# A change to a kernel

A Trainium2 kernel in raw Bass. Each change is traced through the code before it is run; then its result is given, and at the end why.

## The inputs

From the reference program:

~~~python
kernel_name = 'mk_xattn_ffn_d2_seqx_r4_a54dd8'
~~~

The reference program's inputs, by name, type and shape:

~~~text
x: float32 [32, 100, 256]
ctx_1024: float32 [32, 361, 256]
L0_xattn_Wq: float32 [256, 256]
L0_xattn_bq: float32 [256]
L0_xattn_Wk: float32 [256, 256]
L0_xattn_bk: float32 [256]
L0_xattn_Wv: float32 [256, 256]
L0_xattn_bv: float32 [256]
L0_xattn_Wo: float32 [256, 256]
L0_xattn_bo: float32 [256]
L0_ffn_centroids: float32 [8, 256]
L0_ffn_w1: float32 [8, 256, 1024]
L0_ffn_b1: float32 [8, 1024]
L0_ffn_w2: float32 [8, 1024, 256]
L0_ffn_b2: float32 [8, 256]
L0_ffn_gamma: float32 [8, 256]
L0_ffn_beta: float32 [8, 256]
L1_xattn_Wq: float32 [256, 512]
L1_xattn_Wk: float32 [256, 512]
L1_xattn_Wv: float32 [256, 512]
L1_xattn_Wo: float32 [512, 256]
L1_xattn_bo: float32 [256]
L1_ffn_gate_w: float32 [32, 256]
L1_ffn_expert_gate: float32 [32, 128, 256]
L1_ffn_expert_up: float32 [32, 128, 256]
L1_ffn_expert_down: float32 [32, 256, 128]
L1_ffn_shared_gate_w: float32 [128, 256]
L1_ffn_shared_up_w: float32 [128, 256]
L1_ffn_shared_down_w: float32 [256, 128]
~~~

## The kernel

This version passes the check below. Parts that the changes do not touch are left out, as marked.

~~~python
from contextlib import ExitStack
import concourse.bass as bass
from concourse import mybir
F32 = mybir.dt.float32
F32R = mybir.dt.float32r
I32 = mybir.dt.int32
ALU = mybir.AluOpType
ACT = mybir.ActivationFunctionType
AX = mybir.AxisListType
ds = bass.ds
P = 128
NB, S, D = 32, 100, 256
NK = 361
# ... lines 14 to 16 left out
DC = D // P
T = NB * S
E0, F0, FC = 8, 1024, 8
SLOT_TILE = 256
SLOT_SHIFT = 8
N_ST = (T + E0 * (SLOT_TILE - 1)) // SLOT_TILE
SLOTS = N_ST * SLOT_TILE
E1, G1, GE = 32, 8, 4
TOP_G, TOP_K = 4, 8
TT = T // P
EPS = 1e-5
# ... lines 28 to 40 left out
        ins = nc.tensor.matmul(out, x, y, start=first and n == 0, stop=last and n == len(parts) - 1)
    return ins
class Memory:
    in_use = []
    def __init__(self, nc, ctx, stage):
        self.nc, self.ctx, self.stage = nc, ctx, stage
    def sb(self, name, shape, dt=F32):
        return self.ctx.enter_context(self.nc.sbuf_tensor(f"{self.stage}_{name}", shape, dt))
    def ps(self, name, shape=(P, 512)):
        return self.ctx.enter_context(self.nc.psum_tensor(f"{self.stage}_{name}", list(shape), F32))
    def sem(self, name):
        handle = self.nc.alloc_semaphore(name=f"{self.stage}_{name}")
        Memory.in_use.append(handle)
        return handle
# ... lines 55 to 58 left out
def queries_block(nc, lvl, x, q_t, ident, nch, wq_dram, bq_dram, scale, x_dram, q_dram, stats, ident_dram):
    G = 4
    with ExitStack() as ctx:
        m = Memory(nc, ctx, f"q{lvl}")
        wq = m.sb("wq", [P, DC, nch * P])
        bq = m.sb("bq", [P, nch])
        mv = m.sb("mv", [S, NB, 2])
        sd = m.sb("sd", [S, NB])
        rstd = m.sb("rstd", [S, NB])
        xn = [m.sb(f"xn{j}", [S, D]) for j in range(2)]
        xg = [m.sb(f"xg{j}", [P, DC, G * S]) for j in range(2)]
        if q_dram is not None:
            one = m.sb("one", [P, 1])
            q_g = [m.sb(f"q_g{j}", [P, nch, G * S]) for j in range(2)]
            q_s = [[m.sb(f"q_s{j}_{i}", [P, nch, G * S], F32R) for i in range(2)] for j in range(2)]
            q_high, q_low = m.sem("q_high"), m.sem("q_low")
# ... lines 75 to 77 left out
        loaded, stats_done, var_ready, sd_ready, xn_ready, t_done, t_evac, q_done, q_evac = (
            m.sem(n) for n in ("loaded", "stats_done", "var_ready", "sd_ready", "xn_ready",
                               "t_done", "t_evac", "q_done", "q_evac"))
# ... lines 81 to 83 left out
        block = ctx.enter_context(nc.Block())
# ... lines 85 to 106 left out
        def _(pool):
            if q_dram is None:
                return
            nc.gpsimd.memset(one[:, :], 1.0).then_inc(q_low, 1)
            def split(g, half, gp):
                if isinstance(g, int) and g == 0:
                    pool.wait_ge(q_low, 1)
                pool.wait_ge(q_evac, g * nch + nch)
                if not isinstance(g, int) or g >= 2:
                    pool.wait_ge(q_stored[gp], half * 32)
                nc.gpsimd.tensor_tensor(q_s[gp][0][:, :, :], q_g[gp][:, :, :],
                                        one[:, :].unsqueeze(2).to_broadcast([P, nch, G * S]),
                                        ALU.mult).then_inc(q_high, 1)
                pool.wait_ge(q_high, g + 1)
                nc.gpsimd.tensor_tensor(q_s[gp][1][:, :, :], q_g[gp][:, :, :], q_s[gp][0][:, :, :].bitcast(F32),
                                        ALU.subtract).then_inc(q_low, 1)
            peeled(nc.gpsimd, NB // G, split)
        @block.vector
        def _(dve):
# ... lines 126 to 146 left out
            def evacuate(g, half, gp):
                if q_dram is not None and (not isinstance(g, int) or g >= 2):
                    dve.wait_ge(q_low, g)
                for c in range(nch):
                    dve.wait_ge(q_done, g * nch + c + 1)
                    bank = ps_q[(gp * nch + c) % 4]
# ... lines 153 to 166 left out
        def _(act):
            act.wait_ge(var_ready, 1)
            nc.scalar.activation(sd[:, :], sd[:, :], ACT.Sqrt).then_inc(sd_ready, 1)
            def group(g, half, gp):
                if not isinstance(g, int) or g >= 2:
                    act.wait_ge(q_done, (g - 1) * nch)
                for k in range(G):
                    act.wait_ge(t_done, g * G + k + 1)
                    nc.scalar.copy(xg[gp][:, :, k * S:(k + 1) * S],
                                   ps_t[k % 2][:, 0:DC * S].rearrange("p (c s) -> p c s", c=DC)).then_inc(t_evac, 1)
            peeled(nc.scalar, NB // G, group)
        @block.tensor
        def _(pe):
            def project(g, half, gp):
# ... lines 181 to 183 left out
                for c in range(nch):
                    bank = ps_q[(gp * nch + c) % 4]
# ... lines 186 to 203 left out
def attention0_block(nc, x, ident, ctx_dram, wk_dram, wv_dram, wo_dram, bk_dram, bv_dram, bo_dram, q_dram,
                     stats):
    H, PAIRS, DK, VN = 16, 8, 16, 32
# ... lines 207 to 210 left out
    with ExitStack() as ctx:
        m = Memory(nc, ctx, "a0")
        two, three, four = range(2), range(3), range(4)
# ... lines 214 to 255 left out
        block = ctx.enter_context(nc.Block())
        def exists(b):
            return 0 <= b < NB
# ... lines 259 to 295 left out
        def _(pool):
# ... lines 297 to 301 left out
            def split_ctx(b):
                pool.wait_ge(ctx_high, b + 1)
                nc.gpsimd.tensor_tensor(ctx_s[b % 3][1][:, :, :], ctx_t[b % 2][:, :, :],
                                        ctx_s[b % 3][0][:, :, :].bitcast(F32), ALU.subtract).then_inc(ctx_low, 1)
# ... lines 306 to 345 left out
        def _(dve):
# ... lines 347 to 369 left out
            def split_max(b, half):
# ... lines 371 to 374 left out
                at = slice(half * PAIRS, (half + 1) * PAIRS)
# ... lines 376 to 399 left out
            def statistics(b):
                dve.wait_ge(x_ready, b + 1)
                nc.vector.bn_stats(stats[:, b, :], x[:, b, :])
# ... lines 403 to 418 left out
        def _(act):
            act.wait_ge(wk_loaded, 16)
            nc.scalar.copy(wk_s[0][:, :, :], wk_raw[:, :, :]).then_inc(w_high, 1)
            def split_ctx(b):
                act.wait_ge(ctx_loaded[b % 2], 16 * (b // 2 + 1))
                if b >= 3:
                    act.wait_ge(v_done, KC * (b - 2))
                nc.scalar.copy(ctx_s[b % 3][0][:, :, :], ctx_t[b % 2][:, :, :]).then_inc(ctx_high, 1)
# ... lines 427 to 458 left out
            def evacuate_v(b, kc):
# ... lines 460 to 462 left out
                rows = min(P, NK - kc * P)
# ... lines 464 to 486 left out
        def _(pe):
# ... lines 488 to 495 left out
            def project_v(b, kc):
                rows = min(P, NK - kc * P)
# ... lines 498 to 529 left out
            def weighted(b, g):
# ... lines 531 to 535 left out
                for kc in range(KC):
                    rows = min(P, NK - kc * P)
                    for j in four:
                        at = kc * 2 * S + j % 2 * S
# ... lines 540 to 549 left out
            def transpose_out(b):
                pe.wait_ge(o_ready, b + 1)
                rows = o_row[:, :, :].rearrange("p h d -> p (h d)")
# ... lines 553 to 570 left out
            for b in range(-2, NB + 1):
                for s in range(PAIRS):
# ... lines 573 to 599 left out
                    if s == 2 and exists(b - 1):
                        pe.wait_ge(*side_free)
                        unstack(b - 1)
                        side_free = (o_ready, b)
                    if s == 5 and exists(b - 1):
                        pe.wait_ge(*side_free)
                        transpose_out(b - 1)
                        side_free = (ot_ready, b)
                    if s == 7 and exists(b - 1):
# ... lines 609 to 618 stand in the diff
        w_raw = m.sb("w_raw", [P, DC, NCH * P])
        wk_s = [m.sb(f"wk_s{i}", [P, DC, NCH * P], F32R) for i in two]
        wv_s = [m.sb(f"wv_s{i}", [P, DC, NCH * P], F32R) for i in two]
        wo = m.sb("wo", [P, NCH, D])
        bo = m.sb("bo", [S, D])
        ctx_t = [m.sb(f"ctx{j}", [P, DC, NKE]) for j in two]
# ... lines 625 to 630 stand in the diff
        v = [m.sb(f"v{j}", [P, KC, NCH * P]) for j in two]
        neg_max = m.sb("neg_max", [S, 2, H])
        row_sum = m.sb("row_sum", [S, 2, H])
        row_inv = m.sb("row_inv", [S, 2, H])
        prob = [m.sb(f"prob{j}", [S, NKP]) for j in range(6)]
        prob_t = [m.sb(f"prob_t{j}", [P, KC * S]) for j in range(4)]
        o_t = m.sb("o_t", [P, NCH, S])
        ps_s = [m.ps(f"ps_s{j}") for j in three]
        ps_p = [m.ps(f"ps_p{j}") for j in two]
        ps_v = m.ps("ps_v")
# ... lines 641 to 651 stand in the diff
        CLEARED = 10
        block = ctx.enter_context(nc.Block())
        def exists(b):
# ... lines 655 to 660 stand in the diff
        def _(sp):
            def load_ctx(b):
                sp.dma_start(ctx_t[b % 2][:, :, 0:NK], ctx_dram[b]).then_inc(ctx_loaded[b % 2], 16)
# ... lines 664 to 678 stand in the diff
            sp.dma_start(wo[:, :, :], wo_dram).then_inc(loaded, 16)
            sp.dma_start(bo[:, :], bo_dram.partition_broadcast(S)).then_inc(loaded, 16)
            sp.wait_ge(w_low, 1)
            sp.dma_start(w_raw[:, :, :], wv_dram).then_inc(wv_loaded, 16)
            for b in range(-1, NB):
                if exists(b + 1):
                    swap_q(b + 1)
                if exists(b + 3) and b + 3 >= 2:
                    sp.wait_ge(ctx_low, b + 2)
                    load_ctx(b + 3)
                for c in range(NCH):
                    if exists(b + 1):
                        stack_k(b + 1, c)
        @block.gpsimd
        def _(pool):
            for j in two:
                nc.gpsimd.memset(ql[j][:, :, :].bitcast(F32), 0.0).then_inc(cleared, 1)
            def split_ctx(b):
                pool.wait_ge(ctx_high, b + 1)
                nc.gpsimd.tensor_tensor(ctx_s[b % 2][1][:, :, :], ctx_t[b % 2][:, :, :],
                                        ctx_s[b % 2][0][:, :, :].bitcast(F32), ALU.subtract).then_inc(ctx_low, 1)
            def split_w(w_s, n):
                pool.wait_ge(w_high, n + 1)
# ... lines 702 to 716 stand in the diff
                nc.gpsimd.tensor_scalar(prob[n % 6][:, 0:NK], prob[n % 6][:, 0:NK], row_inv[:, b % 2, h:h + 1], None,
# ... lines 718 to 734 stand in the diff
                        split_ctx(b + 2)
        @block.vector
        def _(dve):
            for j in two:
# ... lines 739 to 742 left out
            def reduce(n):
                b, h = n // H, n % H
# ... lines 745 to 747 left out
            def invert(n):
                b, h = n // H, n % H
                dve.wait_ge(p_ready, n + 1)
                if n >= 2 * H:
                    dve.wait_ge(n_ready, n - 2 * H + 1)
                nc.vector.reciprocal(row_inv[:, b % 2, h:h + 1], row_sum[:, b % 2, h:h + 1]).then_inc(inv_ready, 1)
            def copy_transposed(n):
                dve.wait_ge(t_done, n + 1)
# ... lines 756 to 761 stand in the diff
                    dve.wait_ge(k_stacked[(b - 1) % 2], STACKED * ((b - 1) // 2 + 1))
                nc.vector.tensor_tensor(kl[:, c, :], ps_x[c % 2][:, 0:NKE], ks[b % 2][:, c, 0, :].bitcast(F32),
                                        ALU.subtract).then_inc(k_low, 1)
            def evacuate_v(b, kc):
                dve.wait_ge(v_done, KC * b + kc + 1)
                if b >= 2 and kc == 0:
                    dve.wait_ge(pv_done, 4 * (b - 1))
                rows = min(P, NK - kc * P)
                nc.vector.tensor_copy(v[b % 2][0:rows, kc, :], ps_x[(kc + 1) % 2][0:rows, 0:NCH * P]).then_inc(v_ready, 1)
            def add_out(b):
# ... lines 772 to 778 stand in the diff
                        reduce(n)
                    if h == 0 and exists(b):
                        evacuate_v(b, 2)
                    if 1 <= h <= NCH and exists(b + 1):
                        k_lower(b + 1, h - 1)
                    if head_exists(n - 1):
# ... lines 785 to 790 stand in the diff
                        evacuate_v(b + 1, h - 6)
        @block.scalar
        def _(act):
            def split_w(w_s, sem):
                act.wait_ge(sem, 16)
                nc.scalar.copy(w_s[0][:, :, :], w_raw[:, :, :]).then_inc(w_high, 1)
            def split_ctx(b):
                act.wait_ge(ctx_loaded[b % 2], 16 * (b // 2 + 1))
                if b >= 2:
                    act.wait_ge(v_done, KC * (b - 1))
                nc.scalar.copy(ctx_s[b % 2][0][:, :, :], ctx_t[b % 2][:, :, :]).then_inc(ctx_high, 1)
            def probs(n):
                b, h = n // H, n % H
                act.wait_ge(max_ready, n + 1)
                if n >= 6:
                    act.wait_ge(t_done, n - 5)
                if n >= 2 * H:
                    act.wait_ge(inv_ready, n - 2 * H + 1)
                nc.scalar.activation(prob[n % 6][:, 0:NK], ps_s[n % 3][0:S, 0:NK], ACT.Exp, bias=neg_max[:, b % 2, h:h + 1],
                                     accum_out=row_sum[:, b % 2, h:h + 1]).then_inc(p_ready, 1)
            def k_upper(b, c):
                act.wait_ge(k_done, NCH * b + c + 1)
                if b >= 2 and c == 0:
                    act.wait_ge(s_done, (b - 1) * H)
# ... lines 815 to 826 stand in the diff
                nc.scalar.copy(halves(qh[b % 2])[rows, :, j, :], q_sw[b % 2][rows, :, :]).then_inc(q_high, 1)
            def copy_out(b):
                act.wait_ge(pv_done, 4 * b + 4)
                if b >= 1:
                    act.wait_ge(out_done, b)
                nc.scalar.copy(o_t[:, :, :].rearrange("p c s -> p (c s)"), ps_v[:, 0:NCH * S]).then_inc(o_ready, 1)
            split_w(wk_s, wk_loaded)
# ... lines 834 to 840 stand in the diff
                        k_upper(b + 1, h - 1)
                    if head_exists(n):
                        probs(n)
                    if h == 0 and exists(b + 1):
# ... lines 845 to 847 left out
                    if h == 4 and exists(b + 2):
                        split_ctx(b + 2)
# ... lines 850 to 852 left out
        def _(pe):
            def scores(n):
                b, h = n // H, n % H
                if h == 0:
                    pe.wait_ge(k_stacked[b % 2], STACKED * (b // 2 + 1))
                    pe.wait_ge(q_low, 2 * b + 2)
                    pe.wait_ge(q_high, 4 * b + 4)
                if n >= 3:
                    pe.wait_ge(p_ready, n - 2)
                for i, q in enumerate((qh, ql)):
# ... lines 863 to 872 stand in the diff
                ins.then_inc(t_done, 1)
            def weighted(n):
                b, p = n // H, n % H // 2
                if p == 0:
                    pe.wait_ge(v_ready, KC * (b + 1))
                    if b >= 1:
                        pe.wait_ge(o_ready, b)
                pe.wait_ge(t_ready, n + 2)
                for kc in range(KC):
                    rows = min(P, NK - kc * P)
                    for j in two:
                        ins = nc.tensor.matmul(ps_v[64 * j:64 * j + DK, p * S:(p + 1) * S],
                                               v[b % 2][0:rows, kc, (2 * p + j) * DK:(2 * p + j + 1) * DK],
                                               prob_t[(n + j) % 4][0:rows, kc * S:(kc + 1) * S],
                                               start=(kc == 0), stop=(kc == KC - 1))
                ins.then_inc(pv_done, 1)
            def project_k(b, c):
# ... lines 890 to 895 left out
                elif c >= 2:
                    pe.wait_ge(k_low, NCH * b + c - 1)
# ... lines 898 to 901 left out
            def project_out(b):
                pe.wait_ge(o_ready, b + 1)
                if exists(b + 2):
                    pe.wait_ge(k_low, NCH * (b + 2) + 3)
                for c in range(NCH):
                    ins = nc.tensor.matmul(ps_x[0][0:S, 0:D], o_t[:, c, :], wo[:, c, :], start=(c == 0),
                                           stop=(c == NCH - 1))
                ins.then_inc(out_done, 1)
            def project_v(b, kc):
                if kc == 0:
                    pe.wait_ge(k_low, NCH * b + 4)
                elif kc == 1:
                    pe.wait_ge(k_low, NCH * b + 3)
                    if b >= 2:
                        pe.wait_ge(x_ready, b - 1)
                else:
                    pe.wait_ge(v_ready, KC * b + 1)
                rows = min(P, NK - kc * P)
                for k in range(DC):
                    ins = split_product(nc, ps_x[(kc + 1) % 2][0:rows, 0:NCH * P],
                                        [t[:, k, kc * P:kc * P + rows] for t in ctx_s[b % 2]],
# ... lines 923 to 935 stand in the diff
                        weighted(n - PV_LAG)
                    if h < NCH and exists(b + 1):
                        project_k(b + 1, h)
                    if h == 4 and exists(b - 1):
# ... lines 940 to 942 left out
def variances(nc, dve, n, stats, mv, sd, stats_done, stats_before, var_ready):
    for b in range(n):
        last = nc.vector.bn_aggr(mv[:, b, :], stats[:, b, :])
    last.then_inc(stats_done, 1)
    dve.wait_ge(stats_done, stats_before + 1)
    nc.vector.tensor_scalar_add(sd[:, :], mv[:, :, 1], EPS).then_inc(var_ready, 1)
class ExpertWeights:
    def __init__(self, nc, ctx, tile_expert, w1_dram, w2_dram):
        m = Memory(nc, ctx, "w0")
        self.nc, self.tile_expert, self.w1_dram, self.w2_dram = nc, tile_expert, w1_dram, w2_dram
        two = range(2)
# ... lines 954 to 957 left out
        self.w_high, self.w_low = m.sem("w_high"), m.sem("w_low")
        self.w1_loaded = [m.sem(f"w1_loaded{j}") for j in two]
        self.w2_loaded = [m.sem(f"w2_loaded{j}") for j in two]
# ... lines 961 to 972 left out
    def high_parts(self, weight, parts):
        for w, high in zip(self.pieces(weight), self.pieces(parts[0])):
            self.nc.scalar.copy(high, w).then_inc(self.w_high, 1)
    def low_parts(self, engine, tensor_tensor, count, weight, parts):
        for i, (w, high, low) in enumerate(zip(self.pieces(weight), self.pieces(parts[0]), self.pieces(parts[1]))):
            engine.wait_ge(self.w_high, count + i + 1)
            tensor_tensor(low, w, high.bitcast(F32), ALU.subtract).then_inc(self.w_low, 1)
def route_block(nc, weights, x, stats, alpha, slot, tile_expert, ident, xs_dram, cent_dram, tri_dram, prio_dram, starts_dram):
    G = 4
    NG = NB // G
    with ExitStack() as ctx:
# ... lines 984 to 994 left out
        mv = m.sb("mv", [S, NB, 2])
        sd = m.sb("sd", [S, NB])
        rstd = m.sb("rstd", [S, NB])
# ... lines 998 to 1002 left out
        before = m.sb("before", [S, E0, NB])
# ... lines 1004 to 1020 left out
        block = ctx.enter_context(nc.Block())
# ... lines 1022 to 1029 left out
        def _(sp):
            sp.dma_start(cent[:, :, :], cent_dram).then_inc(loaded, 16)
            sp.dma_start(tri[:, :], tri_dram).then_inc(loaded, 16)
            sp.dma_start(prio[:, :], prio_dram.partition_broadcast(S)).then_inc(loaded, 16)
            sp.dma_start(starts[:, :], starts_dram.rearrange("(o n) -> o n", o=1)).then_inc(loaded, 16)
            sp.wait_ge(zero_set, 1)
            zv = xs_dram.rearrange("(q p r) d -> q p (r d)", q=4, p=P)
            for k in range(4):
                sp.dma_start(zv[k], zero[:, :, :].rearrange("p r d -> p (r d)")).then_inc(zeroed, 16)
            sp.wait_ge(slot_ready, 1)
            e = weights.expert(0)
            weights.load_w1(e, 0)
            weights.load_w2(e, 0)
            weights.load_w1(weights.expert(1), 1)
        @block.gpsimd
        def _(pool):
            nc.gpsimd.memset(zero[:, :, :], 0.0).then_inc(zero_set, 1)
            def add_f(g, half, p):
                pool.wait_ge(f_ready, g * G + G)
                nc.gpsimd.tensor_tensor(some(x, g), some(x, g), some(f, g), ALU.add).then_inc(x_ready, 1)
            unrolled(add_f)
            pool.wait_ge(zeroed, 64)
            pool.wait_ge(slot_ready, 1)
            for b in range(NB):
                pool.wait_ge(xh_ready, b + 1)
                nc.gpsimd.indirect_dma_start(
                    out=xs_dram, out_offset=bass.IndirectOffsetOnAxis(ap=slot[:, b:b + 1], axis=0),
                    in_=f[:, b, :], in_offset=None, bounds_check=SLOTS - 1).then_inc(scattered, 16)
            pool.wait_ge(scattered, 16 * NB)
# ... lines 1059 to 1205 left out
def experts0_block(nc, weights, ident, xs_dram, ys_dram, affine_dram, b2_dram):
    H2 = SLOT_TILE // P
    UG = FC // 4
    with ExitStack() as ctx:
        m = Memory(nc, ctx, "e0")
        two = range(2)
# ... lines 1212 to 1224 left out
        (t_done, h_ready, u_done, hid_ready, hid_high, hid_low, y_done, y_ready) = (
            m.sem(n) for n in ("t_done", "h_ready", "u_done", "hid_ready", "hid_high", "hid_low",
                               "y_done", "y_ready"))
# ... lines 1228 to 1230 left out
        block = ctx.enter_context(nc.Block())
        def later(j, n):
            return not isinstance(j, int) or j >= n
        def exists(j):
            return not isinstance(j, int) or j < N_ST
# ... lines 1236 to 1275 left out
        def _(pool):
            def tile(j, half, p):
                if exists(j + 1):
                    weights.low_parts(pool, nc.gpsimd.tensor_tensor, j * 4 + 6, w2[1 - p], w2_s[1 - p])
                if exists(j + 2):
                    weights.low_parts(pool, nc.gpsimd.tensor_tensor, j * 4 + 8, w1[p], w1_s[p])
                pool.wait_ge(y_ready, (j + 1) * H2)
                pool.dma_start(ys_dram[ds(j * SLOT_TILE, SLOT_TILE), :].rearrange("(s p) d -> p s d", p=P),
                               y[p][:, :, :]).then_inc(stored[p], 16)
            peeled(nc.gpsimd, N_ST, tile)
            for p in two:
                pool.wait_ge(stored[p], 16 * N_ST // 2)
# ... lines 1288 to 1329 left out
        def _(act):
            def split(j, half, p, which):
                weight, parts, loaded = ((w1[p], w1_s[p], w1_loaded[p]), (w2[p], w2_s[p], w2_loaded[p]))[which]
# ... lines 1333 to 1359 left out
        def _(pe):
            def transposes(j, half, p):
# ... lines 1362 to 1368 left out
                ins.then_inc(t_done, 1)
# ... lines 1370 to 1395 left out
                if exists(j + 2):
                    transposes(j + 2, half + 1, p)
                down(j, p)
            transposes(0, 0, 0)
# ... lines 1400 to 1433 stand in the diff
    with ExitStack() as ctx:
        m = Memory(nc, ctx, "tk")
        gate = m.sb("gate", [P, DC, E1])
        lower = m.sb("lower", [P, G1 * G1])
        stats = m.sb("stats", [P, TT, 6])
        mv = m.sb("mv", [P, TT, 2])
        sd = m.sb("sd", [P, TT])
        rstd = m.sb("rstd", [P, TT])
        xn = [m.sb(f"xn{j}", [P, D]) for j in range(R)]
# ... lines 1443 to 1456 left out
        (loaded, x_loaded, stats_done, var_ready, sd_ready, xn_ready, t_done, high_ready,
         low_ready, l_done, l_ready, score_ready, chain) = (
            m.sem(n) for n in ("loaded", "x_loaded", "stats_done", "var_ready", "sd_ready",
                               "xn_ready", "t_done", "high_ready", "low_ready", "l_done", "l_ready",
                               "score_ready", "chain"))
        block = ctx.enter_context(nc.Block())
        @block.sync
        def _(sp):
            sp.dma_start(x3_dram.rearrange("(b s) d -> s b d", s=S), x[:, :, :]).then_inc(x_loaded, 16)
            sp.dma_start(gate[:, :, :], gate_dram).then_inc(loaded, 16)
            sp.dma_start(lower[:, :], lower_dram.partition_broadcast(P)).then_inc(loaded, 16)
            sp.wait_ge(x_loaded, 16)
            sp.dma_start(acc[:, :, :], x3_dram.rearrange("(t p) d -> p t d", p=P)).then_inc(x_loaded, 16)
# ... lines 1470 to 1528 left out
        def _(pool):
            for k in range(TT):
                pool.wait_ge(high_ready, 2 * k + 2)
                at = slice(k * P, (k + 1) * P)
                nc.gpsimd.tensor_tensor(x_s[1][:, :, at], xf[k % R][:, :, :], x_s[0][:, :, at].bitcast(F32),
                                        ALU.subtract).then_inc(low_ready, 1)
        @block.scalar
        def _(act):
            act.wait_ge(var_ready, 1)
            nc.scalar.activation(sd[:, :], sd[:, :], ACT.Sqrt).then_inc(sd_ready, 1)
            for k in range(TT):
                act.wait_ge(t_done, k + 1)
                if k >= R:
                    act.wait_ge(l_done, k + 1 - R)
                    act.wait_ge(low_ready, k + 1 - R)
                src = ps_t[k % R][:, 0:DC * P].rearrange("p (c s) -> p c s", c=DC)
                nc.scalar.copy(xf[k % R][:, :, :], src).then_inc(high_ready, 1)
                nc.scalar.copy(x_s[0][:, :, k * P:(k + 1) * P], src).then_inc(high_ready, 1)
            act.wait_ge(l_ready, 2)
            nc.scalar.activation(score[:, :, :].rearrange("p t e -> p (t e)"),
                                 logit[:, :, :].rearrange("p t e -> p (t e)"), ACT.Sigmoid).then_inc(score_ready, 1)
# ... lines 1550 to 1571 left out
def experts1_block(nc, acc, x_s, comb, w_dram, out_dram):
# ... lines 1573 to 1577 left out
    with ExitStack() as ctx:
        m = Memory(nc, ctx, "e1")
        two = range(2)
# ... lines 1581 to 1594 left out
        block = ctx.enter_context(nc.Block())
# ... lines 1596 to 1602 left out
        def _(sp):
            def load(e, half, p):
                if later(e, 2):
                    sp.wait_ge(w_low, e - 1)
                sp.dma_start(w[p][:, :], w_dram[ds(e, 1)].rearrange("o p n -> p (o n)")).then_inc(w_loaded[p], 16)
            peeled(nc.sync, NE, load)
            out = out_dram.rearrange("(t p) d -> p t d", p=P)
            for u in range(NU):
                end = START[u] + UNITS[u]
                sp.wait_ge(acc_ready, (NE - 1) * TT + end)
                sp.dma_start(out[:, START[u]:end, :], acc[:, START[u]:end, :]).then_inc(stored, 16)
            sp.wait_ge(stored, 16 * NU)
        @block.gpsimd
        def _(pool):
            def split_w(e, p):
                pool.wait_ge(w_high, e + 1)
                nc.gpsimd.tensor_tensor(w_s[p][1][:, :], w[p][:, :], w_s[p][0][:, :].bitcast(F32),
                                        ALU.subtract).then_inc(w_low, 1)
            def expert(e, half, p):
                for u in range(NU):
                    n, q = e * NU + u, (p * NU + u) % 2
                    cols = UNITS[u] * P
                    pool.wait_ge(hid_high, n + 1)
                    nc.gpsimd.tensor_tensor(hid_s[q][1][:, 0:cols], hid[q][:, 0:cols],
                                            hid_s[q][0][:, 0:cols].bitcast(F32), ALU.subtract).then_inc(hid_low, 1)
                    if u == SPLIT_W and not (isinstance(e, int) and e == NE - 1):
                        split_w(e + 1, 1 - p)
            split_w(0, 0)
            peeled(nc.gpsimd, NE, expert)
# ... lines 1632 to 1660 left out
        def _(act):
# ... lines 1662 to 1666 left out
            def expert(e, half, p):
                for u in range(NU):
# ... lines 1669 to 1679 left out
                    nc.scalar.copy(hid_s[q][0][:, 0:cols], hid[q][:, 0:cols]).then_inc(hid_high, 1)
# ... lines 1681 to 1685 left out
        def _(pe):
            def down(e, p, u):
                q = (p * NU + u) % 2
                pe.wait_ge(hid_low, e * NU + u + 1)
                for k in range(UNITS[u]):
                    t = START[u] + k
                    at = before(e, u)
                    while at and UNITS[at[1]] <= k:
                        at = before(*at)
                    if at:
                        pe.wait_ge(acc_ready, at[0] * TT + START[at[1]] + k + 1)
                    split_product(nc, ps_d[k][:, 0:D], [h[:, k * P:(k + 1) * P] for h in hid_s[q]],
                                  [v[:, 2 * DC * P:] for v in w_s[p]], True, True).then_inc(d_done, 1)
            def expert(e, half, p):
                pe.wait_ge(w_low, e + 1)
                for u in range(NU):
                    n, q = e * NU + u, (p * NU + u) % 2
                    cols, t0 = UNITS[u] * P, START[u] * P
                    for k, (bank, sem_done) in enumerate(((ps_g[q], g_done), (ps_u[q], u_done))):
# ... lines 1705 to 1716 left out
def program(nc, a):
    xs_dram = nc.dram_tensor("sorted_in", [SLOTS, D], F32).ap()
    ys_dram = nc.dram_tensor("sorted_out", [SLOTS, D], F32).ap()
    x3_dram = nc.dram_tensor("x3", [T, D], F32).ap()
    q_dram = nc.dram_tensor("q_parts", [2, D, T], F32).ap()
    with ExitStack() as ctx:
        m = Memory(nc, ctx, "all")
# ... lines 1724 to 1729 stand in the diff
                         stats)
# ... lines 1731 to 1747 stand in the diff
        tokens_block(nc, x, acc, x_s, comb, ident, x3_dram, a["gate"], a["lower"])
        experts1_block(nc, acc, x_s, comb, a["we1"], a["out"].rearrange("b s d -> (b s) d"))
def kernel(**inputs):
    import numpy as np
    import concourse.bacc as bacc
# ... lines 1753 to 1756 left out
    def column(v):
        return np.ascontiguousarray(np.asarray(v).reshape(-1, P).T)
# ... lines 1759 to 1794 left out
~~~

## The check

Each version is built for the chip and then run in the instruction-level simulator with its race detector on. The run must end, and the outputs must be finite and agree with the reference within bounds. A version can fail by a data race, a semaphore race, a deadlock, NaN or inf, wrong values, a read of memory that it has not written, or a refusal by the build. The simulator fills memory that was never written with NaN and refuses most reads of bytes that still belong to an earlier tile.

## Change 1, to the kernel above

~~~diff
--- before.py
+++ after.py
@@ -609,10 +609,11 @@
                         pe.wait_ge(*side_free)
                         project_out(b - 1)
                         side_free = (x_ready, b)
-def attention1_block(nc, x, q_t, ident, ctx_dram, wk_dram, wv_dram, wo_dram, bo_dram):
+def attention1_block(nc, x, ident, stats, alpha, slot, ys_dram, ctx_dram, wq_dram, wk_dram, wv_dram, wo_dram, bo_dram):
     H, DK, NCH = 8, 64, 4
     STACKED = 16 * 8
     T_LAG, PV_LAG = 3, 5
+    Q_AT, SCALE = 304, 64 ** -0.5
     with ExitStack() as ctx:
         m = Memory(nc, ctx, "a1")
         two, three = range(2), range(3)
@@ -625,6 +626,13 @@
         ctx_s = [[m.sb(f"ctx{j}_s{i}", [P, DC, NKE], F32R) for i in two] for j in two]
         kl = m.sb("kl", [P, NCH, NKE], F32R)
         ks = [m.sb(f"ks{j}", [P, NCH, 2, NKE], F32R) for j in two]
+        wq = m.sb("wq", [P, DC, NCH * P])
+        y = [m.sb(f"y{j}", [S, D]) for j in three]
+        mv = [m.sb(f"mv{j}", [S, 2]) for j in two]
+        rstd = [m.sb(f"rstd{j}", [S, 1]) for j in two]
+        xn = [m.sb(f"xn{j}", [S, D]) for j in two]
+        xg = [m.sb(f"xg{j}", [P, DC, 2, S]) for j in two]
+        q_t = [m.sb(f"q_t{j}", [P, NCH, 2 * S]) for j in two]
         q_sw = [m.sb(f"q_sw{j}", [P, NCH, S]) for j in two]
         qh = [m.sb(f"qh{j}", [P, H, S], F32R) for j in two]
         ql = [m.sb(f"ql{j}", [P, H, S], F32R) for j in two]
@@ -641,11 +649,14 @@
         ps_x = [m.ps(f"ps_x{j}") for j in two]
         (wk_loaded, wv_loaded, loaded, cleared, w_high, w_low, ctx_high, ctx_low, q_high, q_low, k_done, k_high, k_low,
          v_done, v_ready, s_done, max_ready, p_ready, inv_ready, n_ready, t_done, t_ready, pv_done, o_ready, out_done,
-         xb_ready, x_ready) = (
+         xb_ready, x_ready, combined, stats_done, var_ready, rstd_ready, xn_ready, xt_done, xt_ready, qp_done,
+         qp_ready) = (
             m.sem(n) for n in
             ("wk_loaded", "wv_loaded", "loaded", "cleared", "w_high", "w_low", "ctx_high", "ctx_low", "q_high", "q_low",
              "k_done", "k_high", "k_low", "v_done", "v_ready", "s_done", "max_ready", "p_ready", "inv_ready", "n_ready",
-             "t_done", "t_ready", "pv_done", "o_ready", "out_done", "xb_ready", "x_ready"))
+             "t_done", "t_ready", "pv_done", "o_ready", "out_done", "xb_ready", "x_ready", "combined", "stats_done", "var_ready",
+             "rstd_ready", "xn_ready", "xt_done", "xt_ready", "qp_done", "qp_ready"))
+        gathered = [m.sem(f"gathered{j}") for j in three]
         ctx_loaded = [m.sem(f"ctx_loaded{j}") for j in two]
         k_stacked = [m.sem(f"k_stacked{j}") for j in two]
         q_swapped = [m.sem(f"q_swapped{j}") for j in two]
@@ -655,6 +666,10 @@
             return 0 <= b < NB
         def head_exists(n):
             return 0 <= n < NB * H
+        def group_exists(b):
+            return b % 2 == 0 and exists(b + 2)
+        def of_batch(b):
+            return slice(b % 2 * S, (b % 2 + 1) * S)
         def halves(tile):
             return tile[:, :, :].rearrange("p (c j) s -> p c j s", j=2)
         @block.sync
@@ -664,15 +679,17 @@
             def swap_q(b):
                 if b >= 2:
                     sp.wait_ge(q_high, 4 * (b - 1))
-                at = slice(b * S, (b + 1) * S)
-                sp.dma_start(q_sw[b % 2][64:128, :, :], q_t[0:64, :, at]).then_inc(q_swapped[b % 2], 16)
-                sp.dma_start(q_sw[b % 2][0:64, :, :], q_t[64:128, :, at]).then_inc(q_swapped[b % 2], 16)
+                sp.wait_ge(qp_ready, NCH * (b // 2 + 1))
+                q = q_t[b // 2 % 2]
+                sp.dma_start(q_sw[b % 2][64:128, :, :], q[0:64, :, of_batch(b)]).then_inc(q_swapped[b % 2], 16)
+                sp.dma_start(q_sw[b % 2][0:64, :, :], q[64:128, :, of_batch(b)]).then_inc(q_swapped[b % 2], 16)
             def stack_k(b, c):
                 sp.wait_ge(k_low, NCH * b + c + 1)
                 sp.dma_start(ks[b % 2][64:128, c, 0, :].bitcast(F32), kl[0:64, c, :].bitcast(F32)
                              ).then_inc(k_stacked[b % 2], 16)
                 sp.dma_start(ks[b % 2][0:64, c, 1, :].bitcast(F32), kl[64:128, c, :].bitcast(F32)
                              ).then_inc(k_stacked[b % 2], 16)
+            sp.dma_start(wq[:, :, :], wq_dram).then_inc(loaded, 16)
             sp.dma_start(w_raw[:, :, :], wk_dram).then_inc(wk_loaded, 16)
             load_ctx(0)
             load_ctx(1)
@@ -702,15 +719,27 @@
                 nc.gpsimd.tensor_tensor(w_s[1][:, :, :], w_raw[:, :, :], w_s[0][:, :, :].bitcast(F32),
                                         ALU.subtract).then_inc(w_low, 1)
             def split_q(b):
-                at = slice(b * S, (b + 1) * S)
                 pool.wait_ge(q_high, 4 * b + 2)
                 if b >= 2:
                     pool.wait_ge(s_done, (b - 1) * H)
                 for j in two:
                     rows = slice(64 * j, 64 * j + 64)
-                    nc.gpsimd.tensor_tensor(halves(ql[b % 2])[rows, :, j, :], q_t[rows, :, at],
+                    nc.gpsimd.tensor_tensor(halves(ql[b % 2])[rows, :, j, :], q_t[b // 2 % 2][rows, :, of_batch(b)],
                                             halves(qh[b % 2])[rows, :, j, :].bitcast(F32), ALU.subtract).then_inc(q_low, 1)
                     pool.wait_ge(q_low, 2 * b + j + 1)
+            def gather(b):
+                if b >= 3:
+                    pool.wait_ge(combined, b - 2)
+                nc.gpsimd.indirect_dma_start(
+                    out=y[b % 3][:, :], out_offset=None, in_=ys_dram,
+                    in_offset=bass.IndirectOffsetOnAxis(ap=slot[:, b:b + 1], axis=0),
+                    bounds_check=SLOTS - 1).then_inc(gathered[b % 3], 16)
+            def invert_deviation(b):
+                pool.wait_ge(var_ready, b + 1)
+                if b >= 2:
+                    pool.wait_ge(xn_ready, b - 1)
+                nc.gpsimd.tensor_scalar(rstd[b % 2][:, :], mv[b % 2][:, 1:2], EPS, -0.5, ALU.add,
+                                        ALU.pow).then_inc(rstd_ready, 1)
             def normalise(n):
                 b, h = n // H, n % H
                 pool.wait_ge(inv_ready, n + 1)
@@ -718,17 +747,23 @@
                                         ALU.mult).then_inc(n_ready, 1)
             def add_bo(b):
                 nc.gpsimd.tensor_tensor(x[:, b, :], x[:, b, :], bo[:, :], ALU.add).then_inc(xb_ready, 1)
+            gather(0)
+            gather(1)
             split_w(wk_s, 0)
             split_ctx(0)
             split_w(wv_s, 1)
-            pool.wait_ge(loaded, 32)
-            for b in range(-1, NB + 1):
+            pool.wait_ge(loaded, 48)
+            for b in range(-4, NB + 1):
                 for h in range(H):
                     n = b * H + h
                     if head_exists(n - 1):
                         normalise(n - 1)
                     if h == 1 and exists(b + 1):
                         split_q(b + 1)
+                    if h == 2 and exists(b + 6):
+                        gather(b + 6)
+                    if h == 3 and exists(b + 4):
+                        invert_deviation(b + 4)
                     if h == 3 and exists(b - 1):
                         add_bo(b - 1)
                     if h == 5 and exists(b + 2):
@@ -756,6 +791,33 @@
                 if n >= 4:
                     dve.wait_ge(pv_done, (n - 4) // 2 + 1)
                 nc.vector.tensor_copy(prob_t[n % 4][:, :], ps_p[n % 2][:, 0:KC * S]).then_inc(t_ready, 1)
+            def combine(b):
+                dve.wait_ge(gathered[b % 3], 16 * (b // 3 + 1))
+                nc.vector.scalar_tensor_tensor(x[:, b, :], y[b % 3][:, :], alpha[:, b:b + 1], x[:, b, :], ALU.mult,
+                                               ALU.add).then_inc(combined, 1)
+            def statistics(b):
+                dve.wait_ge(combined, b + 1)
+                nc.vector.bn_stats(stats[:, b, :], x[:, b, :]).then_inc(stats_done, 1)
+            def deviation(b):
+                dve.wait_ge(stats_done, b + 1)
+                nc.vector.bn_aggr(mv[b % 2][:, :], stats[:, b, :]).then_inc(var_ready, 1)
+            def layer_norm(b):
+                dve.wait_ge(rstd_ready, b + 1)
+                if b >= 2:
+                    dve.wait_ge(xt_done, b - 1)
+                nc.vector.tensor_scalar(xn[b % 2][:, :], x[:, b, :], mv[b % 2][:, 0:1], rstd[b % 2][:, :],
+                                        ALU.subtract, ALU.mult).then_inc(xn_ready, 1)
+            def copy_normed(b, bank):
+                dve.wait_ge(xt_done, b + 1)
+                nc.vector.tensor_copy(xg[b // 2 % 2][:, :, b % 2, :],
+                                      bank[:, Q_AT:Q_AT + DC * S].rearrange("p (c s) -> p c s", c=DC)).then_inc(xt_ready, 1)
+            def copy_q(g, c, bank):
+                dve.wait_ge(qp_done, NCH * g + c + 1)
+                if g >= 2 and c == 0:
+                    dve.wait_ge(q_low, 2 * (2 * g - 2))
+                    dve.wait_ge(q_high, 4 * (2 * g - 2))
+                nc.vector.tensor_scalar(q_t[g % 2][:, c, :], bank[:, Q_AT:Q_AT + 2 * S], SCALE, None,
+                                        ALU.mult).then_inc(qp_ready, 1)
             def k_lower(b, c):
                 dve.wait_ge(k_high, NCH * b + c + 1)
                 if b >= 1 and c == 0:
@@ -772,7 +834,7 @@
                 dve.wait_ge(out_done, b + 1)
                 dve.wait_ge(xb_ready, b + 1)
                 nc.vector.tensor_tensor(x[:, b, :], ps_x[0][0:S, 0:D], x[:, b, :], ALU.add).then_inc(x_ready, 1)
-            for b in range(-1, NB + 1):
+            for b in range(-4, NB + 1):
                 for h in range(H):
                     n = b * H + h
                     if head_exists(n):
@@ -785,6 +847,20 @@
                         invert(n - 1)
                     if head_exists(n - T_LAG):
                         copy_transposed(n - T_LAG)
+                    bank = ps_p[(n - T_LAG) % 2]
+                    if h < NCH and group_exists(b):
+                        copy_q(b // 2 + 1, h, bank)
+                    if exists(b + 4):
+                        if h == 0:
+                            combine(b + 4)
+                        if h == 1:
+                            statistics(b + 4)
+                        if h == 2:
+                            deviation(b + 4)
+                        if h == 4:
+                            layer_norm(b + 4)
+                        if h == 5:
+                            copy_normed(b + 4, bank)
                     if h == 5 and exists(b - 1):
                         add_out(b - 1)
                     if h >= 6 and exists(b + 1):
@@ -815,12 +891,13 @@
                 nc.scalar.copy(ks[b % 2][:, c, :, :], ps_x[c % 2][:, 0:NKE].unsqueeze(1).to_broadcast([P, 2, NKE])
                                ).then_inc(k_high, 1)
             def own_q(b):
-                at = slice(b * S, (b + 1) * S)
+                act.wait_ge(qp_ready, NCH * (b // 2 + 1))
                 if b >= 2:
                     act.wait_ge(s_done, (b - 1) * H)
                 for j in two:
                     rows = slice(64 * j, 64 * j + 64)
-                    nc.scalar.copy(halves(qh[b % 2])[rows, :, j, :], q_t[rows, :, at]).then_inc(q_high, 1)
+                    nc.scalar.copy(halves(qh[b % 2])[rows, :, j, :], q_t[b // 2 % 2][rows, :, of_batch(b)]
+                                   ).then_inc(q_high, 1)
             def swapped_q(b, j):
                 act.wait_ge(q_swapped[b % 2], 32 * (b // 2 + 1))
                 rows = slice(64 - 64 * j, 128 - 64 * j)
@@ -834,7 +911,7 @@
             act.wait_ge(cleared, CLEARED)
             split_ctx(0)
             split_w(wv_s, wv_loaded)
-            for b in range(-1, NB + 1):
+            for b in range(-4, NB + 1):
                 for h in range(H):
                     n = b * H + h
                     if 1 <= h <= NCH and exists(b + 1):
@@ -863,10 +940,28 @@
                     ins = nc.tensor.matmul(ps_s[n % 3][0:S, 0:NKE], q[b % 2][:, h, :], ks[b % 2][:, h // 2, h % 2, :],
                                            start=(i == 0), stop=(i == 1))
                 ins.then_inc(s_done, 1)
+            def bank_free(n):
+                if n >= 2:
+                    pe.wait_ge(t_ready, n - 1)
+            def transpose_normed(b, bank):
+                pe.wait_ge(xn_ready, b + 1)
+                if b >= 4 and b % 2 == 0:
+                    pe.wait_ge(qp_done, NCH * (b // 2 - 1))
+                for c in range(DC):
+                    ins = nc.tensor.transpose(bank[:, Q_AT + c * S:Q_AT + (c + 1) * S], xn[b % 2][:, c * P:(c + 1) * P],
+                                              ident[0:S, 0:S])
+                ins.then_inc(xt_done, 1)
+            def project_q(g, c, bank):
+                pe.wait_ge(xt_ready, 2 * g + 2)
+                if c >= 2:
+                    pe.wait_ge(qp_ready, NCH * g + c - 1)
+                for k in range(DC):
+                    ins = nc.tensor.matmul(bank[:, Q_AT:Q_AT + 2 * S], wq[:, k, c * P:(c + 1) * P],
+                                           xg[g % 2][:, k, :, :].rearrange("p b s -> p (b s)"), start=(k == 0),
+                                           stop=(k == DC - 1))
+                ins.then_inc(qp_done, 1)
             def transpose(n):
                 pe.wait_ge(n_ready, n + 1)
-                if n >= 2:
-                    pe.wait_ge(t_ready, n - 1)
                 for kc in range(KC):
                     ins = nc.tensor.transpose(ps_p[n % 2][:, kc * S:(kc + 1) * S], prob[n % 6][:, kc * P:(kc + 1) * P],
                                               ident[0:S, 0:S])
@@ -923,13 +1018,23 @@
                                         [w[:, k, :] for w in wv_s], k == 0, k == DC - 1)
                 ins.then_inc(v_done, 1)
             pe.wait_ge(cleared, CLEARED)
-            pe.wait_ge(loaded, 32)
+            pe.wait_ge(loaded, 48)
             pe.wait_ge(w_low, 2)
-            for b in range(-1, NB + 1):
+            for b in range(-4, NB + 1):
                 for h in range(H):
                     n = b * H + h
                     if head_exists(n):
                         scores(n)
+                    bank = ps_p[(n - T_LAG) % 2]
+                    bank_free(min(n - T_LAG, NB * H - 1))
+                    if h < NCH and group_exists(b):
+                        project_q(b // 2 + 1, h, bank)
+                    if h in (4, 5) and group_exists(b):
+                        pe.wait_ge(qp_ready, NCH * (b // 2 + 1) + h - 1)
+                    if h == 5 and exists(b + 4):
+                        transpose_normed(b + 4, bank)
+                    if h == 7 and exists(b + 4):
+                        pe.wait_ge(xt_ready, b + 5)
                     if head_exists(n - T_LAG):
                         transpose(n - T_LAG)
                     if h % 2 == 1 and head_exists(n - PV_LAG):
@@ -1400,34 +1505,6 @@
             transposes(1, 0, 1)
             up(0, 0)
             peeled(nc.tensor, N_ST, tile)
-def combine_block(nc, x, stats, alpha, slot, ys_dram):
-    NG = 4
-    with ExitStack() as ctx:
-        m = Memory(nc, ctx, "cb")
-        y = m.sb("y", [S, NB, D])
-        x_ready = m.sem("x_ready")
-        gathered = [m.sem(f"gathered{j}") for j in range(NG)]
-        block = ctx.enter_context(nc.Block())
-        @block.gpsimd
-        def _(pool):
-            for b in range(NB):
-                nc.gpsimd.indirect_dma_start(
-                    out=y[:, b, :], out_offset=None, in_=ys_dram,
-                    in_offset=bass.IndirectOffsetOnAxis(ap=slot[:, b:b + 1], axis=0),
-                    bounds_check=SLOTS - 1).then_inc(gathered[b // (NB // NG)], 16)
-        @block.vector
-        def _(dve):
-            def statistics(b):
-                dve.wait_ge(x_ready, b + 1)
-                nc.vector.bn_stats(stats[:, b, :], x[:, b, :])
-            for j in range(NG):
-                dve.wait_ge(gathered[j], 16 * NB // NG)
-                for b in range(j * NB // NG, (j + 1) * NB // NG):
-                    nc.vector.scalar_tensor_tensor(x[:, b, :], y[:, b, :], alpha[:, b:b + 1], x[:, b, :], ALU.mult,
-                                                   ALU.add).then_inc(x_ready, 1)
-                    if b:
-                        statistics(b - 1)
-            statistics(NB - 1)
 def tokens_block(nc, x, acc, x_s, comb, ident, x3_dram, gate_dram, lower_dram):
     R = 4
     LT = 512 // E1
@@ -1724,6 +1801,8 @@
         ident = m.sb("ident", [P, P])
         x = m.sb("x", [S, NB, D])
         stats = m.sb("stats", [S, NB, 6])
+        alpha = m.sb("alpha", [S, NB])
+        slot = m.sb("slot", [S, NB], I32)
         queries_block(nc, 0, x, None, ident, 2, a["wq0"], a["bq0"], 16 ** -0.5, a["x"], q_dram, stats,
                       a["ident"])
         attention0_block(nc, x, ident, a["ctx"], a["wk0"], a["wv0"], a["wo0"], a["bk0"], a["bv0"], a["bo0"], q_dram,
@@ -1731,17 +1810,12 @@
         recycle(nc)
         with ExitStack() as c:
             mr = Memory(nc, c, "r")
-            alpha = mr.sb("alpha", [S, NB])
-            slot = mr.sb("slot", [S, NB], I32)
             tile_expert = mr.sb("tile_expert", [1, N_ST], I32)
             weights = ExpertWeights(nc, c, tile_expert, a["w1"], a["w2"])
             route_block(nc, weights, x, stats, alpha, slot, tile_expert, ident, xs_dram, a["cent"], a["tri"], a["prio"], a["starts"])
             experts0_block(nc, weights, ident, xs_dram, ys_dram, a["affine"], a["b2"])
-            combine_block(nc, x, stats, alpha, slot, ys_dram)
-        with ExitStack() as c:
-            q_t = Memory(nc, c, "l1").sb("q_t", [P, 4, T])
-            queries_block(nc, 1, x, q_t, ident, 4, a["wq1"], None, 64 ** -0.5, None, None, stats, None)
-            attention1_block(nc, x, q_t, ident, a["ctx"], a["wk1"], a["wv1"], a["wo1"], a["bo1"])
+        attention1_block(nc, x, ident, stats, alpha, slot, ys_dram, a["ctx"], a["wq1"], a["wk1"], a["wv1"], a["wo1"],
+                         a["bo1"])
         acc = m.sb("acc", [P, TT, D])
         x_s = [m.sb(f"x_s{i}", [P, DC, T], F32R) for i in range(2)]
         comb = m.sb("comb", [P, E1 + 1, TT])
~~~

### Trace

1. The diff, hunk by hunk.
 - Signature of `attention1_block`: takes `stats, alpha, slot, ys_dram, wq_dram`; adds `Q_AT` 304 and `SCALE`.
 - New SBUF: `wq`, `y` x3, `mv`, `rstd`, `xn`, `xg`, `q_t` x2.
 - Semaphores: nine names, plus `gathered` x3.
 - Helpers `group_exists` and `of_batch`.
 - SP: `swap_q` waits on `qp_ready`; `wq` is loaded on `loaded`.
 - Pool: `split_q` indexing, `gather`, `invert_deviation`, `loaded` 48, loop from -4.
 - DVE: combine, statistics, normalise, `copy_q`; loop from -4.
 - ACT: `own_q` waits on `qp_ready`; loop from -4.
 - PE: `bank_free`, `transpose_normed`, `project_q`, `loaded` 48, loop from -4. These use banks `ps_p`.
 - `combine_block` and the second `queries_block` call go; `alpha` and `slot` move outward.

2. Space and shapes. The old `q_t` held 4·3200·4 = 51200 bytes per partition. The new tiles come to about 4096 + 3072 + 2048 + 3200 + 6400 plus small ones, near 18.9 KB, so attention1 shrinks. `alpha` and `slot` add 256 bytes to the other stages, whose totals cannot be formed from what is printed. In a `ps_p` bank the head transposes take columns 0 to 299 and the new data 304 to 503, inside 512 fp32.

3. `loaded`. Three DMAs increment it: `wq`, `wo`, `bo`, so 48 in all. All three are issued before `sp.wait_ge(w_low, 1)`, so the new bound is reachable.

4. Gather ring. `gather(3)` waits for `combined` 1, meaning `combine(0)` has read `y[0]`. `combine(3)` waits for `gathered[0]` at 32. At the last trip, `gather(31)` waits for 29, which is `combine(28)`, the previous user of `y[1]`. `slot` and `alpha` come from `route_block`, and `experts0_block` waits for its stores to `ys_dram`. The ring is ordered.

5. Layer norm chain. `statistics` waits on `combined`, `deviation` on `stats_done`, the Pool on `var_ready`, `layer_norm` on `rstd_ready`. `mv[b % 2]` is overwritten two batches later, after `layer_norm(b)` waited on `rstd_ready`, so the Pool's read is over. `xn` is guarded by `xt_done`, `rstd` by `xn_ready`. Could `add_bo(31)` overtake the read of `x` in `layer_norm(31)`? `split_q(31)` precedes it on the Pool and hangs on `q_high`, `qp_ready`, `qp_done`, `xt_ready` and `xn_ready`, which covers that read.

6. PSUM banks. The Trainium skill's PSUM page says two engines on one bank and quadrant collide even at different addresses, so column separation is not enough. At iteration n the bank is `(n - 3) % 2`, next touched at n + 2. `bank_free` there covers `copy_transposed(n - 3)` only. The later `copy_q` reads are covered by `qp_ready` of `NCH * g + c - 1` at h = 2, 3 and by the waits at h = 4, 5. The normed copy of h = 5 is covered by the `xt_ready` wait at h = 7. Within one iteration the DVE runs `copy_transposed` first, which waits for the PE's last write to the bank. No collision here.

7. `q_t` and `xg` reuse. For g = 2, `copy_q` waits for `q_low` 4 and `q_high` 8, so batches 0 and 1 are split and their swap DMAs were waited for by the ACT. `transpose_normed(4)` waits for `qp_done` 4, so group 0 has read `xg[0]`. Group 0 is produced at b = -2 and first needed by `own_q(0)` at b = -1, which avoids a cycle.

8. Longer loops. Do the old bodies stay empty for b = -4, -3, -2? Those under `exists(b + 1)` do. The ACT has `if h == 4 and exists(b + 2):` then `split_ctx(b + 2)`. The old loop began at b = -1, so its first call was `split_ctx(1)`, with `split_ctx(0)` called before the loop. Now b = -2 gives `exists(0)`, true, so the ACT calls `split_ctx(0)` a second time. The call before the loop is still printed: `act.wait_ge(cleared, CLEARED)`, `split_ctx(0)`, `split_w(wv_s, wv_loaded)`. The Pool repeats it too: `if h == 5 and exists(b + 2):` with `split_ctx(b + 2)`, next to the kept `split_ctx(0)` before its loop.

9. What the second call touches. On the ACT it waits for `ctx_loaded[0]` at 16, already met; b = 0 skips the `v_done` wait. It then writes `ctx_s[0][0]` again and raises `ctx_high` to 2. The Pool's first `split_ctx(0)` reads `ctx_s[0][0]` after `ctx_high` 1. Does anything make the ACT's second write follow that read? Between them the ACT waits only for `wv_loaded`, whose DMA follows `w_low` 1, that is `split_w(wk_s, 0)`. That Pool instruction comes before the first `split_ctx(0)`, so the read is left unordered against the write.

10. Further along. The Pool's repeat at (-2, 5) waits for `ctx_high` 1, already true, rewrites `ctx_s[0][1]` and raises `ctx_low` to 2. The SP, after `swap_q(0)`, waits for `ctx_low` 1 and reloads `ctx_t[0]` with batch 2. The first split suffices for that, so the DMA write is unordered against the repeated reads of `ctx_t[0]`. `qp_ready` 4 gates it, but neither repeat increments anything on that path: the ACT's is tied to nothing, and the Pool's (-2, 5) comes after `invert_deviation(2)` at (-2, 3).

11. The counts are shifted for good. At (-1, 5) the Pool's `split_ctx(1)` waits for `ctx_high` 2, met by the ACT's duplicate, while the ACT writes `ctx_s[1][0]` only at (-1, 4). The Pool's earlier waits in that trip reach the ACT only through `own_q(0)` at h = 0 and `k_upper(0, 1)` at h = 2. So the Pool may read a tile still being written, or never written. In steady state `ctx_low` runs one ahead, so the SP may load into `ctx_t` before its batch is split.

12. Left-out lines. ACT lines 850 to 852 and PE lines 890 to 895 are not printed; no hidden line can stop a call whose condition is printed. Nothing here deadlocks: the extra increments only release waits early.

13. Weighing. The new layer norm, gather and bank hand-offs hold. The loop start at -4 repeats `split_ctx(0)` on ACT and Pool, leaving accesses to `ctx_s` and `ctx_t` unordered on every schedule. Reading an unwritten `ctx_s[1][0]`, or wrong values from batch 2's context, depends on timing and ranks after that. The forecast is a data race reported in the first trips of attention1.

Verdict before the run: it fails with a data race (chance of passing: 4 in 100).

### Result

The version was refused by the build.

~~~text
AssertionError: tensor_scalar on nc.gpsimd: op0=add and op1=pow must each be one of bypass, add, subtract, mult, max, min, is_equal, is_gt, is_ge, is_le, is_lt, the Pool engine's TENSOR_SCALAR op set (neuron-cc: NCC_IXCG966 "Instruction engine check failed (Pool)"; a bit-vector op pair is a Vector-engine-only form there, NCC_IBIR766). not_equal and the bit-vector ops run on nc.vector.tensor_scalar; divide, pow, mod and abs_max on neither engine's tensor_scalar
  line 1817, in program: attention1_block(nc, x, ident, stats, alpha, slot, ys_dram, a["ctx"], a["wq1"], a["wk1"], a["wv1"], a["wo1"],
  line 709, in attention1_block: @block.gpsimd
  line 766, in _: invert_deviation(b + 4)
  line 741, in invert_deviation: nc.gpsimd.tensor_scalar(rstd[b % 2][:, :], mv[b % 2][:, 1:2], EPS, -0.5, ALU.add,
~~~

## Trying a fix

The message refuses `tensor_scalar` on `nc.gpsimd`: `op1=pow` is outside the Pool set and, by its text, runs on neither engine's `tensor_scalar`. The change set this off in `invert_deviation`, which applies `EPS, -0.5, ALU.add, ALU.pow` to `mv[b % 2][:, 1:2]`. Moving it to the DVE would not help. This repair supplies the inverse root in three waited steps: the Pool adds `EPS`, the ACT applies `ACT.Sqrt`, the DVE takes the reciprocal before `layer_norm`. The root goes at ACT h = 3, after `probs(n)`, because the Pool's add stands at h = 3 and the DVE's use at h = 4. Steps 8 to 11 also hold: the loops from -4 repeat `split_ctx(0)` on ACT and Pool, so both calls need `b >= -1`.

~~~diff
--- before.py
+++ after.py
@@ -658,4 +658,5 @@
              "rstd_ready", "xn_ready", "xt_done", "xt_ready", "qp_done", "qp_ready"))
         gathered = [m.sem(f"gathered{j}") for j in three]
+        eps_added, sd_ready = m.sem("eps_added"), m.sem("sd_ready")
         ctx_loaded = [m.sem(f"ctx_loaded{j}") for j in two]
         k_stacked = [m.sem(f"k_stacked{j}") for j in two]
@@ -735,10 +736,10 @@
                     in_offset=bass.IndirectOffsetOnAxis(ap=slot[:, b:b + 1], axis=0),
                     bounds_check=SLOTS - 1).then_inc(gathered[b % 3], 16)
-            def invert_deviation(b):
+            def add_eps(b):
                 pool.wait_ge(var_ready, b + 1)
                 if b >= 2:
                     pool.wait_ge(xn_ready, b - 1)
-                nc.gpsimd.tensor_scalar(rstd[b % 2][:, :], mv[b % 2][:, 1:2], EPS, -0.5, ALU.add,
-                                        ALU.pow).then_inc(rstd_ready, 1)
+                nc.gpsimd.tensor_scalar(rstd[b % 2][:, :], mv[b % 2][:, 1:2], EPS, None,
+                                        ALU.add).then_inc(eps_added, 1)
             def normalise(n):
                 b, h = n // H, n % H
@@ -764,8 +765,8 @@
                         gather(b + 6)
                     if h == 3 and exists(b + 4):
-                        invert_deviation(b + 4)
+                        add_eps(b + 4)
                     if h == 3 and exists(b - 1):
                         add_bo(b - 1)
-                    if h == 5 and exists(b + 2):
+                    if h == 5 and b >= -1 and exists(b + 2):
                         split_ctx(b + 2)
         @block.vector
@@ -803,4 +804,6 @@
                 nc.vector.bn_aggr(mv[b % 2][:, :], stats[:, b, :]).then_inc(var_ready, 1)
             def layer_norm(b):
+                dve.wait_ge(sd_ready, b + 1)
+                nc.vector.reciprocal(rstd[b % 2][:, :], rstd[b % 2][:, :]).then_inc(rstd_ready, 1)
                 dve.wait_ge(rstd_ready, b + 1)
                 if b >= 2:
@@ -908,4 +911,7 @@
                     act.wait_ge(out_done, b)
                 nc.scalar.copy(o_t[:, :, :].rearrange("p c s -> p (c s)"), ps_v[:, 0:NCH * S]).then_inc(o_ready, 1)
+            def root(b):
+                act.wait_ge(eps_added, b + 1)
+                nc.scalar.activation(rstd[b % 2][:, :], rstd[b % 2][:, :], ACT.Sqrt).then_inc(sd_ready, 1)
             split_w(wk_s, wk_loaded)
             act.wait_ge(cleared, CLEARED)
@@ -919,9 +925,11 @@
                     if head_exists(n):
                         probs(n)
+                    if h == 3 and exists(b + 4):
+                        root(b + 4)
                     if h == 0 and exists(b + 1):
                         own_q(b + 1)
                     if h == 3 and exists(b - 1):
                         copy_out(b - 1)
-                    if h == 4 and exists(b + 2):
+                    if h == 4 and b >= -1 and exists(b + 2):
                         split_ctx(b + 2)
                     if h in (5, 6) and exists(b + 1):
~~~

No `pow` remains in the printed code; `rstd` passes Pool, ACT, DVE under `eps_added`, `sd_ready` and `rstd_ready`, and its reuse still waits for `xn_ready`. The guards leave one `split_ctx(0)` per engine, so `ctx_high` and `ctx_low` count batches again. The new ACT wait needs only Pool and DVE work up to h = 3, so no cycle is seen. Two more semaphores are offset by those of the removed blocks. The SBUF total and the hidden lines remain a risk. Chance of passing: 80 in 100.

The patched version failed with a data race.

~~~text
RaceCondition: Serialization hazard (Pool instruction with Q7 core 4 reading SBUF partitions 64-79 then Pool instruction with Q7 core 0 reading SBUF partitions 64-79): the earlier instruction completes at semaphore $175 >= 32 and engine Pool has only waited for $175 >= 16 when the current instruction issues; two Q7 cores both reading, or both writing, the same 16 SBUF partitions at the same time can corrupt data and hang the Pool engine (seen on trn2 hardware). Make the Pool engine wait for the earlier instruction's completion before it issues the current one.
Earlier instruction:
[cut]
~~~

### A second try, on top of the first

The first try's `pow` fault is gone; the run now shows a fault that the build refusal hid. The message is cut before it names the instructions, so they are inferred. Only `split_q` starts Pool compute at partition 64, so at j = 1 core 0 reads 64-79. An earlier operand from partition 0 puts core 4 there. A count of 32 after 16 fits the second DMA of a `gathered` semaphore: before `split_q(0)` at (-1, 1), `gather(3)` and `gather(4)` are issued, while `add_eps(2)` shows only batches 0 to 2 combined. `q_low` covers compute, not those DMAs. Before `split_q(b)`, gathers b + 3 and b + 4 can be the unconfirmed ones, as they are before `split_q(0)`, so the Pool waits for both there; the change's `gather` calls set this off.

~~~diff
--- before.py
+++ after.py
@@ -721,4 +721,7 @@
                                         ALU.subtract).then_inc(w_low, 1)
             def split_q(b):
+                for k in (b + 3, b + 4):
+                    if exists(k):
+                        pool.wait_ge(gathered[k % 3], 16 * (k // 3 + 1))
                 pool.wait_ge(q_high, 4 * b + 2)
                 if b >= 2:
~~~

Every gather issued before `split_q(b)` is then complete: b + 3 and b + 4 by the new waits, older ones through `combined` and `var_ready`. The waits name DMAs already issued, so they cannot deadlock, and the next increment of each semaphore is issued by the Pool after its wait. In the other direction `q_low` is already awaited after j = 1. The remaining risk is a further fault beyond the first trips, or that the cut message meant another pair. Chance of passing: 77 in 100.

The patched version passed the check.

The build accepts the normalisation chain and the check passes; the patched version was not run on a chip. The patch cures both reported faults. The `b >= -1` guards and the two `gathered` waits were not tested singly. The cut message does not name the two instructions; that they are a gather and the upper half of `split_q` is inferred from the code, and the pass after the two waits agrees with it. The patch gives up overlap of those gathers with both halves of `split_q`, though only the half that starts at partition 64 needs the order. The first forecast's "needs only Pool and DVE work up to h = 3" is false: `reduce` needs PE scores, and `invert` waits for `p_ready` from the ACT.

## Why change 1 failed

The rule that decides the build is the builder's operator set: both operators of a Pool `tensor_scalar` must be in it, and no schedule or semaphore value matters. Before the change the printed route to the deviation was a Vector `tensor_scalar_add` followed by a ScalarE `ACT.Sqrt`, and the Pool's `tensor_scalar` in `normalise` used `ALU.mult`, which is in the set.

The second fault has its own rule, from the race message. Two Q7 cores must not both read, or both write, the same 16 SBUF partitions at once, and in a Pool compute instruction the cores are counted from the start partition of the operand. Where two Pool instructions would put different cores on the same 16 partitions in this way, the earlier one's completion must be awaited in between. An indirect DMA completes on its own semaphore, so a wait on a compute instruction issued after it does not cover it where that instruction's engine had not learned of the DMA's completion. Before the change the gathers stood in `combine_block`, apart from `split_q`; the change put both into one Pool stream. Up to two gathers are outstanding before a `split_q`, and waiting for them supplies the missing order.

On a chip. The build refuses this version, so no program exists and nothing reaches a chip.

The trace in hindsight. Step 5 missed the fault that decided the build. It follows `rstd_ready` and `var_ready` through `invert_deviation` but never tests `ALU.add,` / `ALU.pow` as operators of a Pool `tensor_scalar`; step 1 lists the function and no step checks its legality. The printed line alone holds the engine, the instruction and the operators; given the builder's operator set, it shows the refusal before any run.

Step 4 orders the ring of `y` tiles but asks only who reads and writes `y`, `slot`, `alpha` and `ys_dram`. It does not compare the start partitions of `gather` and `split_q` on the Pool, which is where the second fault lay.

Steps 8 to 11 found a further fault that the code supports: `split_ctx(0)` runs before the loop and again at b = -2, on ACT and Pool. The patched version guards both repeats, so it does not have it. Its effect was not run, because the build stops first. Step 13 is false where it says that the new layer norm and gather hand-offs hold: the build refuses the first, and the second lacks the order against `split_q`. It also ranked a schedule fault first without excluding a build refusal.

To carry over. When a change moves arithmetic to the Pool engine as a `tensor_scalar`, check each operator against the set that engine accepts before tracing any ordering; a refusal by the build comes before every race. When a change brings indirect DMAs into a Pool stream, compare the SBUF operands and start partitions with those of the compute instructions around them, and wait for the earlier instruction where two different cores would both read, or both write, the same 16 partitions.
